# A change to a kernel

A Trainium2 kernel in raw Bass. Each change is traced through the code before it is run; then its result is given, and at the end why.

## The inputs

From the reference program:

~~~python
kernel_name = 'mk_hybrid_d2_jaxref_r8_3f3c28'
~~~

The reference program's inputs, by name, type and shape:

~~~text
L0_attn_a_x: float32 [4, 1024, 128]
L0_attn_a_W_in: float32 [128, 128]
L0_attn_a_b_in: float32 [128]
L0_attn_a_log_A: float32 [16, 8]
L0_attn_a_B_p: float32 [16, 8]
L0_attn_a_C_p: float32 [16, 8]
L0_attn_a_W_out: float32 [128, 128]
L0_attn_a_b_out: float32 [128]
L0_attn_a_gamma: float32 [128]
L0_attn_a_beta: float32 [128]
L0_attn_b_Wq: float32 [128, 128]
L0_attn_b_bq: float32 [128]
L0_attn_b_Wk: float32 [128, 128]
L0_attn_b_bk: float32 [128]
L0_attn_b_Wv: float32 [128, 128]
L0_attn_b_bv: float32 [128]
L0_ffn_gate: float32 [128, 8]
L0_ffn_experts_w1: float32 [8, 128, 512]
L0_ffn_experts_w2: float32 [8, 512, 128]
L0_ffn_experts_w3: float32 [8, 128, 512]
L1_attn_a_Wq: float32 [128, 128]
L1_attn_a_bq: float32 [128]
L1_attn_a_Wk: float32 [128, 128]
L1_attn_a_bk: float32 [128]
L1_attn_a_Wv: float32 [128, 128]
L1_attn_a_bv: float32 [128]
L1_attn_a_Wp: float32 [128, 128]
L1_attn_a_bp: float32 [128]
L1_attn_a_rel_bias_table: float32 [32, 16]
L1_attn_b_w_qkv: float32 [128, 3072]
L1_attn_b_w_out: float32 [1024, 128]
L1_attn_b_ln_g: float32 [128]
L1_attn_b_ln_b: float32 [128]
L1_attn_b_mem_beta: float32 [1, 16, 1, 1]
L1_ffn_w_router: float32 [128, 4]
L1_ffn_w_v: float32 [4, 128, 1024]
L1_ffn_w_proj: float32 [4, 512, 128]
~~~

## The kernel

This version passes the check below. Parts that the changes do not touch are left out, as marked.

~~~python
from contextlib import ExitStack
import concourse.bass as bass
from concourse import mybir
F32 = mybir.dt.float32
U32 = mybir.dt.uint32
I32 = mybir.dt.int32
ALU = mybir.AluOpType
ACT = mybir.ActivationFunctionType
AX_X = mybir.AxisListType.X
P = 128
BATCH, SEQ = 4, 1024
NT = BATCH * SEQ // P
CT = 4
CHUNK = CT * P
NC_ = NT // CT
EPS = 1e-5
class Scope:
    def __init__(self, nc, ctx, prefix):
        self.nc, self.ctx, self.prefix, self.sems = nc, ctx, prefix, []
    def sb(self, name, shape, dt=F32):
        return self.ctx.enter_context(self.nc.sbuf_tensor(f"{self.prefix}_{name}", shape, dt))
    def ps(self, name, shape, dt=F32):
# ... lines 23 to 29 left out
class Chain:
    def __init__(self, eng, sem, base=0):
        self.eng, self.sem, self.base, self.n = eng, sem, base, 0
    def mark(self, ins):
        self.n += 1
        return ins.then_inc(self.sem, 1)
    def wait(self):
        hold(self.eng, self.sem, self.base + self.n)
    def link(self, ins):
        self.mark(ins)
        self.wait()
# ... lines 41 to 45 left out
def bl(ap, n):
    return ap.unsqueeze(2).to_broadcast([ap.shape[0], ap.shape[1], n])
def tile_of(t, n):
    return t[:, bass.ds(n, 1), :].rearrange("p a d -> p (a d)")
def some(k):
    return not isinstance(k, int) or k > 0
def load_and_constants(nc, g, x):
    with ExitStack() as ctx:
# ... lines 54 to 57 left out
        with nc.Block() as block:
            @block.sync
            def _(sp):
                xs = x.rearrange("b (n p) d -> p (b n) d", p=P)
                for c in range(NC_):
                    sp.dma_start(g.X[:, CT * c:CT * c + CT, :], xs[:, CT * c:CT * c + CT, :]).then_inc(x_loaded, 16)
                g.load_weights(sp)
            @block.gpsimd
            def _(pool):
                nc.gpsimd.memset(g.ident[:], 0.0).then_inc(zeroed, 1)
                nc.gpsimd.memset(g.eps[:], EPS)
                nc.gpsimd.memset(g.ones[:], 1.0)
                nc.gpsimd.iota(g.iota8[:], pattern=[[1, 8]], base=0, channel_multiplier=0,
                               allow_small_or_imprecise_dtypes=True)
                pool.wait_ge(zeroed, 1)
                nc.gpsimd.affine_select(out=g.ident[:], in_=g.ident[:], compare_op=ALU.not_equal, fill=1.0,
                                        base=0, pattern=[[-1, P]], channel_multiplier=1)
            @block.vector
            def _(dve):
                dve.wait_ge(x_loaded, 16 * NC_)
                for n in range(NT):
                    last = nc.vector.bn_stats(raw[:, n, :], g.X[:, n, :])
                last.then_inc(stats_done, 1)
                dve.wait_ge(stats_done, 1)
                for n in range(NT):
                    nc.vector.bn_aggr(g.MV[:, n, :], raw[:, n, :])
# ... lines 84 to 90 left out
        self.std_ready, self.rs_ready = s.sem("std_ready"), s.sem("rs_ready")
# ... lines 92 to 106 left out
        last = nc.vector.bn_stats(raw[:, k, :], tile_of(g.X, c * CT + k))
    ch.link(last)
    for k in range(CT):
        last = nc.vector.bn_aggr(g.mv4[:, k, :], raw[:, k, :])
    ch.link(last)
    return nc.vector.tensor_copy(g.MV[:, bass.ds(c * CT, CT), :], g.mv4[:])
def ssm_layer(nc, g, w_in_t, b_in, log_a, b_p, c_p, w_out_t, b_out, gamma, beta):
    with ExitStack() as ctx:
# ... lines 115 to 129 left out
        setup, chain, e_ready = s.sem("setup"), s.sem("chain"), s.sem("e_ready")
        consts_ready = s.sem("consts_ready")
        xn_ready, xn_turned, xt_ready = s.sem("xn_ready"), s.sem("xn_turned"), s.sem("xt_ready")
# ... lines 133 to 135 left out
        with nc.Block() as block:
            @block.sync
            def _(sp):
                for dst, src in ((win[:], w_in_t), (wout[:], w_out_t),
                                 (cols[:, 0:1], b_in.rearrange("(p a) -> p a", a=1)),
                                 (cols[:, 1:2], log_a.rearrange("h (d a) -> (h d) a", a=1)),
                                 (cols[:, 2:3], b_p.rearrange("h (d a) -> (h d) a", a=1)),
                                 (cols[:, 3:4], c_p.rearrange("h (d a) -> (h d) a", a=1)),
                                 (rows[:, 0, :], gamma.partition_broadcast(P)),
                                 (rows[:, 1, :], beta.partition_broadcast(P))):
                    sp.dma_start(dst, src).then_inc(loaded, 16)
                for k in range(CT):
                    sp.dma_start(bo4[:, k, :], b_out.rearrange("(a n) -> a n", a=1)).then_inc(loaded, 16)
            @block.scalar
            def _(act):
                norm.act_std(act)
                act.wait_ge(loaded, 16 * 12)
                nc.scalar.activation(cols[:, 6:7], cols[:, 1:2], ACT.Exp).then_inc(e_ready, 1)
                act.wait_ge(consts_ready, 1)
                def incoming(c):
                    act.wait_ge(xn_turned, c + 1)
                    nc.scalar.activation(xt[:], ps_t[:], ACT.Copy).then_inc(xt_ready, 1)
                    act.wait_ge(h_ready, c + 1)
                    act.wait_ge(y_ready, c + 1)
                    nc.scalar.activation(bh[:], ps_h[:], ACT.Identity, bias=cols[:, 5:6], scale=cols[:, 2:3]).then_inc(bh_ready, 1)
                def outgoing(c):
                    act.wait_ge(mv_ready, c + 1)
                    nc.scalar.activation(so[:], mv[:, :, 1], ACT.Sqrt, bias=g.eps[:, 0:1]).then_inc(so_ready, 1)
                incoming(0)
                with act.Fori(1, NC_) as c:
                    incoming(c)
                    outgoing(c - 1)
                outgoing(NC_ - 1)
            @block.tensor
            def _(pe):
                pe.wait_ge(consts_ready, 1)
                with pe.Fori(0, NC_ // 2) as i:
                    for u in range(2):
                        c = i * 2 + u
                        pe.wait_ge(xn_ready, c + 1)
                        for k in range(CT):
                            last = nc.tensor.transpose(ps_t[:, k * P:k * P + P], norm.xn[:, k, :], g.ident[:])
                        last.then_inc(xn_turned, 1)
                        pe.wait_ge(xt_ready, c + 1)
                        pe.wait_ge(y_ready, c + 1)
                        nc.tensor.matmul(ps_h[:], win[:], xt[:], start=True, stop=True).then_inc(h_ready, 1)
                        pe.wait_ge(y_ready, c + 2)
                        pe.wait_ge(o_used, c + 1)
                        nc.tensor.matmul(ps_o[:].rearrange("p a b -> p (a b)"), g.ones[0:1, :], bo4[:].rearrange("p a b -> p (a b)"), start=True, stop=False, skip_group_check=True)
                        for k in range(CT):
                            last = nc.tensor.matmul(ps_o[:, k, :], y[:, u, k * P:k * P + P], woc[:], start=False, stop=True, skip_group_check=True)
                        last.then_inc(o_ready, 1)
            @block.vector
            def _(dve):
# ... lines 190 to 197 left out
                dve.sem_inc(y_ready, 1)
                dve.sem_inc(o_used, 1)
                dve.sem_inc(consts_ready, 1)
# ... lines 201 to 204 left out
                def outgoing(c):
# ... lines 206 to 221 left out
                    xc = g.X[:, bass.ds(c * CT, CT), :]
# ... lines 223 to 225 left out
                norm.dve_rows(0).then_inc(xn_ready, 1)
                scan(0, 0)
                with dve.Fori(0, NC_ // 2 - 1) as i:
                    for u in range(2):
                        c = i * 2 + (u + 1)
                        norm.dve_rows(c).then_inc(xn_ready, 1)
                        outgoing(c - 1)
                        scan(c, 1 - u)
                norm.dve_rows(NC_ - 1).then_inc(xn_ready, 1)
                outgoing(NC_ - 2)
# ... lines 236 to 248 stand in the diff
        s = Scope(nc, ctx, name)
        std, rstd = s.sb("std", [P, NT]), s.sb("rstd", [P, NT])
        xn = s.sb("xn", [P, NT, P])
        xt = s.sb("xt", [P, 4, CHUNK])
        lg = s.sb("logits", [P, NT, E])
# ... lines 254 to 260 stand in the diff
        keep, upto, rank = s.sb("keep", [P, E, NT]), s.sb("upto", [P, E, NT]), s.sb("rank", [P, E, NT])
        place = s.sb("place", [P, top, NT, E])
# ... lines 263 to 275 stand in the diff
        xs, xst = s.sb("xs", [P, XS, P]), s.sb("xst", [P, 2, P])
        sg, hid = s.sb("sg", [P, 2, CHUNK]), s.sb("hid", [P, 2, CHUNK])
        up_w = s.sb("up_w", [P, WS, 2 * CHUNK])
        ys = s.sb("ys", [P, YS, P])
        got = s.sb("got", [P, top, NT, P])
        raw = s.sb("raw", [P, NT, 6])
        xn_rows = nc.dram_tensor(f"{name}_x", (NT * P, P), F32).ap()
        y_rows = nc.dram_tensor(f"{name}_y", (K * P + SLOTS * P, P), F32).ap()
# ... lines 284 to 299 stand in the diff
        with nc.Block() as block:
            @block.sync
            def _(sp):
                rows = xn_rows.rearrange("(p n) d -> p n d", n=NT)
                for c in range(NC_):
                    sp.wait_ge(S["xn_ready"], c + 1)
                    sp.dma_start(rows[:, c * CT:c * CT + CT, :], xn[:, c * CT:c * CT + CT, :]).then_inc(S["xn_stored"], 16)
                sp.wait_ge(S["table_ready"], 1)
                for n in range(SLOTS):
                    e = nc.values_load(table_e[0:1, n:n + 1], engines=(mybir.EngineType.SP,), min_val=0, max_val=E - 1,
                                       skip_runtime_bounds_check_because="table_e counts the experts that end before a slot and is cut at E - 1 by VectorE")
                    if n >= WS:
                        sp.wait_ge(S["u_ready"], n - WS + 1)
                    for dst, src in up_of(up_w[:, n % WS, :], e):
# ... lines 314 to 323 stand in the diff
                nc.gpsimd.memset(later[:], -1.0).then_inc(S["made"], 1)
                nc.gpsimd.memset(keep[:], 1.0).then_inc(S["made"], 1)
                nc.gpsimd.memset(ones_bf[:], 1.0).then_inc(S["made"], 1)
                pool.wait_ge(S["made"], 3)
                nc.gpsimd.affine_select(out=later[:], in_=later[:], compare_op=ALU.is_ge, fill=0.0,
# ... lines 329 to 344 stand in the diff
                    if n >= XS:
                        pool.wait_ge(S["x_turned"], n - XS + 1)
                    nc.gpsimd.indirect_dma_start(out=xs[:, n % XS, :], out_offset=None, in_=xn_rows[:, :],
                                                 in_offset=bass.IndirectOffsetOnAxis(ap=token_at[:, n:n + 1], axis=0)).then_inc(xs_loaded[n % XS], 16)
                def scatter(n):
                    pool.wait_ge(S["y_copied"], n + 1)
                    nc.gpsimd.indirect_dma_start(out=y_rows[:, :], out_offset=bass.IndirectOffsetOnAxis(ap=result_at[:, n:n + 1], axis=0),
# ... lines 352 to 354 left out
                pool.wait_ge(S["place_ready"], 1)
# ... lines 356 to 359 left out
                for c in range(NC_):
                    if pool_adds(c):
                        if top == 2:
                            pool.wait_ge(S["first_added"], c + 1)
                            pool.wait_ge(S["weighted"], c + 1)
                        else:
                            pool.wait_ge(y_loaded[c], top * 16)
                        xc = g.X[:, c * CT:c * CT + CT, :]
                        nc.gpsimd.tensor_tensor(xc, xc, got[:, top - 1, c * CT:c * CT + CT, :], ALU.add).then_inc(S["x_ready"], 1)
            @block.scalar
            def _(act):
                nc.scalar.activation(std[:], g.MV[:, :, 1], ACT.Sqrt, bias=g.eps[:, 0:1]).then_inc(S["std_ready"], 1)
                act.wait_ge(S["made"], MADE)
                nc.scalar.activation(later_bf[:], later[:], ACT.Copy).then_inc(S["later_ready"], 1)
                for c in range(NC_):
                    act.wait_ge(S["xn_turned"], c + 1)
                    if c >= 4:
                        act.wait_ge(S["lg_ready"], c - 3)
                    nc.scalar.activation(xt[:, c % 4, :], ps[:, c % 4, :], ACT.Copy).then_inc(S["xt_ready"], 1)
# ... lines 379 to 384 stand in the diff
                def silu(n):
                    act.wait_ge(S["g_ready"], n + 1)
                    if n >= 2:
                        act.wait_ge(S["hid_ready"], n - 1)
                    nc.scalar.activation(sg[:, n % 2, :], ps[:, n % 2, :], ACT.Silu).then_inc(S["silu_ready"], 1)
# ... lines 390 to 395 left out
                if top == 2:
                    for c in range(NC_):
                        act.wait_ge(y_loaded[c], top * 16)
                        for t in range(c * CT, c * CT + CT):
                            last = nc.scalar.activation(got[:, 1, t, :], got[:, 1, t, :], ACT.Copy, scale=w_all[:, 1, t:t + 1])
                        last.then_inc(S["weighted"], 1)
            @block.tensor
            def _(pe):
                def turn(c):
                    pe.wait_ge(S["xn_ready"], c + 1)
                    if c >= 4:
                        pe.wait_ge(S["xt_ready"], c - 3)
                    for k in range(CT):
                        last = nc.tensor.transpose(ps[:, c % 4, k * P:k * P + P], xn[:, c * CT + k, :], g.ident[:])
                    last.then_inc(S["xn_turned"], 1)
                def logits(c):
                    pe.wait_ge(S["xt_ready"], c + 1)
                    for k in range(CT):
                        last = nc.tensor.matmul(ps_l[:, c * CT + k, :], xt[:, c % 4, k * P:k * P + P], gate_w[:], start=True, stop=True)
                    last.then_inc(S["lg_ready"], 1)
                pe.wait_ge(g.weights_loaded, weights)
                turn(0)
                turn(1)
                for c in range(2, NC_):
                    turn(c)
                    logits(c - 2)
                logits(NC_ - 2)
                logits(NC_ - 1)
# ... lines 424 to 436 stand in the diff
                        pe.wait_ge(S["xst_ready"], n)
                    nc.tensor.transpose(ps[:, 4, 0:P], xs[:, n % XS, :], g.ident[:]).then_inc(S["x_turned"], 1)
                def expert_of(n):
                    return nc.values_load(table_e[0:1, n:n + 1], engines=(mybir.EngineType.PE,), min_val=0, max_val=E - 1,
                                          skip_runtime_bounds_check_because="table_e counts the experts that end before a slot and is cut at E - 1 by VectorE")
# ... lines 442 to 452 left out
                pe.wait_ge(S["table_ready"], 1)
# ... lines 454 to 473 left out
            def _(dve):
                ch = Chain(dve, S["chain"])
                dve.wait_ge(S["std_ready"], 1)
                ch.link(nc.vector.reciprocal(rstd[:], std[:]))
                for c in range(NC_):
                    for t in range(c * CT, c * CT + CT):
# ... lines 480 to 491 stand in the diff
                    if r:
                        ch.link(nc.vector.scalar_tensor_tensor(lg[:], hot[:, 0], -3.0e38, ps_l, ALU.mult, ALU.add))
                    ch.link(nc.vector.tensor_reduce(best[:, r], here, AX_X, ALU.max))
                    ch.link(nc.vector.tensor_tensor(is_best[:], here, bl(best[:, r], E), ALU.is_equal))
# ... lines 496 to 507 stand in the diff
                total = upto[:, :, NT - 1]
                ch.link(nc.vector.tensor_scalar(tiles[:], total, 63.5, 1.0 / P, ALU.add, ALU.mult))
                ch.link(nc.vector.tensor_scalar(tiles[:], tiles[:], HALF, None, ALU.add))
                ch.link(nc.vector.tensor_scalar(tiles[:], tiles[:], HALF, None, ALU.subtract))
                ch.link(nc.vector.tensor_tensor_scan(done[:], g.ones[:, 0:E], tiles[:], 0.0, ALU.mult, ALU.add))
                nc.vector.tensor_tensor(rank[:], upto[:], ps_rank, ALU.add)
                ch.link(nc.vector.scalar_tensor_tensor(start[:], done[:], -63.5 / P, tiles[:], ALU.add, ALU.subtract))
                ch.link(nc.vector.scalar_tensor_tensor(rank[:], bl(start[:], NT), float(P), rank[:], ALU.mult, ALU.add))
                for r in range(top):
                    last = nc.vector.tensor_tensor(place[:, r], hot[:, r], rank[:].rearrange("p e t -> p t e"), ALU.mult)
                ch.link(last)
# ... lines 519 to 546 stand in the diff
                    ch.link(nc.vector.reciprocal(w_all[:, 0, :], wsum[:]))
                    ch.link(nc.vector.tensor_tensor(w_all[:, 1, :], w_all[:, 0, :], ex[:], ALU.mult))
                def hidden(n):
# ... lines 550 to 553 left out
                    nc.vector.tensor_tensor(hid[:, n % 2, :], sg[:, n % 2, :], ps[:, 2 + n % 2, :], ALU.mult).then_inc(S["hid_ready"], 1)
                def rows(n):
# ... lines 556 to 558 left out
                    nc.vector.tensor_copy(ys[:, n % YS, :], ps[:, 5, 0:P]).then_inc(S["y_copied"], 1)
# ... lines 560 to 563 left out
                rows(SLOTS - 1)
                def fold(c):
                    dve.wait_ge(y_loaded[c], top * 16)
                    if top == 2:
                        for t in range(c * CT, c * CT + CT):
                            last = nc.vector.scalar_tensor_tensor(g.X[:, t, :], got[:, 0, t, :], w_all[:, 0, t:t + 1], g.X[:, t, :], ALU.mult, ALU.add)
# ... lines 570 to 581 stand in the diff
                    for t in range(c * CT, c * CT + CT):
                        nc.vector.bn_aggr(g.MV[:, t, :], raw[:, t, :])
# ... lines 584 to 591 stand in the diff
    LM = 64
    RUN = SEQ // LM
    PER = P // RUN
    WIN = LM - PER
    with ExitStack() as ctx:
# ... lines 597 to 602 left out
        nmx, sums, rs = s.sb("nmx", [P, TB, 2]), s.sb("sums", [P, TB, 2]), s.sb("rs", [P, TB, 2])
        eq, ek = s.sb("eq", [P, 4, P]), s.sb("ek", [P, 4, P])
        kk, k3 = s.sb("kk", [P, 4, P]), s.sb("k3", [P, 4, P])
        bias = s.sb("bias", [P, 3 * P])
# ... lines 607 to 611 left out
        loaded, made, chain, spread = (s.sem(n) for n in ("loaded", "made", "chain", "spread"))
        xn_ready, turned, copied = s.sem("xn_ready"), s.sem("turned"), s.sem("copied")
# ... lines 614 to 616 left out
        o_ready, x_added = s.sem("o_ready"), s.sem("x_added")
# ... lines 618 to 620 left out
        with nc.Block() as block:
            @block.sync
            def _(sp):
                for i, (m, b) in enumerate(((wq, bq), (wk, bk), (wv, bv))):
                    sp.dma_start(w[:, i, :], m).then_inc(loaded, 16)
                    sp.dma_start(brow[:, i, :], b.rearrange("(a n) -> a n", a=1)).then_inc(loaded, 16)
            @block.gpsimd
            def _(pool):
                nc.gpsimd.memset(avg[:], 1.0 / RUN).then_inc(made, 1)
                pool.wait_ge(made, 1)
                nc.gpsimd.affine_select(out=avg[:], in_=avg[:], compare_op=ALU.is_ge, fill=0.0, base=RUN * WIN,
                                        pattern=[[-RUN, WIN + LM]], channel_multiplier=1).then_inc(made, 1)
                pool.wait_ge(made, 2)
                nc.gpsimd.affine_select(out=avg[:], in_=avg[:], compare_op=ALU.is_ge, fill=0.0, base=RUN - 1 - RUN * WIN,
                                        pattern=[[RUN, WIN + LM]], channel_multiplier=-1).then_inc(made, 1)
            @block.scalar
            def _(act):
# ... lines 638 to 641 left out
                def sequence(b, last):
                    for t in range(TB + 2):
                        n = b * TB + t
                        if t < TB:
# ... lines 646 to 649 left out
                            nc.scalar.activation(eq[:, t % 4, :], ps_qkv[:, t % 4, 0:P], ACT.Exp, bias=nmx[:, t, 0:1], accum_out=sums[:, t, 0:1]).then_inc(exp_ready, 1)
# ... lines 651 to 662 left out
            def _(pe):
                pe.wait_ge(loaded, 16 * 6)
                pe.wait_ge(made, 3)
                pe.sem_inc(acc_done, 4)
                nc.tensor.matmul(ps_lm[:, 0:3 * P], g.ones[0:1, :], brow[:].rearrange("p a b -> p (a b)"), start=True, stop=True).then_inc(spread, 1)
                pe.wait_ge(spread, 2)
                def turn(b, h):
                    pe.wait_ge(xn_ready, b * 2 + h + 1)
# ... lines 671 to 716 left out
            def _(dve):
                norm.dve_rstd(dve)
                dve.sem_inc(k3_ready, 4)
                dve.sem_inc(copied, 1)
                dve.wait_ge(spread, 1)
                nc.vector.tensor_copy(bias[:], ps_lm[:, 0:3 * P]).then_inc(spread, 1)
# ... lines 723 to 773 left out
def causal_layer(nc, g, wq, bq, wk, bk, wv, bv, wp, bp, table, wq_sw, bq_sw, wk_sw, bk_sw, rope, onehot):
    H, D = 16, 8
    TB = SEQ // P
# ... lines 777 to 785 left out
    BF = mybir.dt.bfloat16
    blocks = [(q4, kt) for q4 in range(2) for kt in range(4 * q4 + 4)]
    NB = len(blocks)
    NS = NB * G4
    ROWS = G4 * TB
    QUOTA = [2, 2, 2, 3, 4, 4, 4, 3, 2, 2, 2, 2]
    LAG = 3
# ... lines 793 to 799 left out
    def walk(turn_x=idle, project=idle, split=idle, values=idle, stack=idle, top=idle, join=idle, lower=idle,
# ... lines 801 to 814 left out
        def maxima(v, first, count):
            nonlocal n
            u, vb = v // NB + 1, v % NB
            base = sum(QUOTA[(i - LAG) % NB] for i in range(vb))
# ... lines 819 to 877 left out
    with ExitStack() as ctx:
# ... lines 879 to 907 left out
        ps = s.ps("ps", [P, 8, 512])
# ... lines 909 to 913 left out
        wide_made, std_ready, rs_ready = s.sem("wide_made"), s.sem("std_ready"), s.sem("rs_ready")
        filled, zeroed = s.sem("filled"), s.sem("zeroed")
        chain = s.sem("chain")
        xn_ready, xt_ready = s.sem("xn_ready"), s.sem("xt_ready")
# ... lines 918 to 925 left out
        y_copied, yy_ready, oT_ready, x_added = (s.sem(n) for n in ("y_copied", "yy_ready", "oT_ready", "x_added"))
# ... lines 927 to 932 left out
        with nc.Block() as block:
            @block.sync
            def _(sp):
# ... lines 936 to 981 left out
            def _(pool):
                nc.gpsimd.memset(zero_row, 0.0).then_inc(filled, 1)
                pool.wait_ge(filled, 1)
                nc.gpsimd.memset(table_sb[32:33, :], 1.0).then_inc(filled, 1)
                for k in range(3):
                    pool.wait_ge(filled, 2 + k)
                    nc.gpsimd.memset(stacks[64:KM, k, 1], 1.0).then_inc(filled, 1)
                pool.wait_ge(filled, 5)
                nc.gpsimd.memset(vp[:, :, :, :, D:D + 1], 1.0).then_inc(filled, 1)
                pool.wait_ge(filled, 6)
                nc.gpsimd.memset(m_far[:], NEG).then_inc(filled, 1)
            @block.scalar
            def _(act):
# ... lines 995 to 1047 left out
            def _(pe):
# ... lines 1049 to 1078 left out
                def top(u, t, n):
# ... lines 1080 to 1111 left out
                def products(u, bi):
                    u, bi = (u, bi - 1) if bi else (u - 1, NB - 1)
                    q4, kt = blocks[bi]
                    lo, _, hi = span(q4, kt)
# ... lines 1116 to 1150 left out
            def _(dve):
# ... lines 1152 to 1196 left out
                def top(u, t, n):
# ... lines 1198 to 1254 left out
def memory_layer(nc, g, wq, wq_sw, wk, wk_sw, wv, w_out, ln_g, ln_b, mem_beta, rope):
    H, D, SEG = 16, 64, 32
# ... lines 1257 to 1259 left out
    PB = QH // 2
    SCALE = D ** -0.5
    E1 = D + 1
    PR, NU, SC = 0, PB * E1, 2 * PB * E1
    N = W * NQ
    with ExitStack() as ctx:
# ... lines 1266 to 1292 left out
        ps = s.ps("ps", [P, 8, 512])
# ... lines 1294 to 1301 left out
        S = {n: s.sem(n) for n in names}
# ... lines 1303 to 1333 left out
        with nc.Block() as block:
            @block.sync
            def _(sp):
                for i, m in enumerate((wq, wq_sw, wk, wk_sw)):
                    sp.dma_start(w4[:, i], m.rearrange("d (n f) -> d n f", f=P)).then_inc(S["loaded"], 16)
                sp.dma_start(wv_s[:], wv).then_inc(S["loaded"], 16)
                sp.dma_start(wo[:], w_out.rearrange("(n f) d -> f n d", f=P)).then_inc(S["loaded"], 16)
                sp.dma_start(lncol[:, 0:1], ln_g.rearrange("(p a) -> p a", a=1)).then_inc(S["loaded"], 16)
                sp.dma_start(lncol[:, 1:2], ln_b.rearrange("(p a) -> p a", a=1)).then_inc(S["loaded"], 16)
                sp.dma_start(cs[:], rope).then_inc(S["loaded"], 16)
                sp.dma_start(gate[:, 0, :], mem_beta.rearrange("a h b c -> (a h b c)").partition_broadcast(P)).then_inc(S["loaded"], 16)
            @block.gpsimd
            def _(pool):
                nc.gpsimd.memset(mask[:], 0.0).then_inc(S["made"], 1)
                for b in range(BATCH):
                    pool.wait_ge(S["made"], b + 1)
                    nc.gpsimd.affine_select(out=mask[32 * b:32 * b + 32], in_=mask[32 * b:32 * b + 32], compare_op=ALU.is_ge, fill=-1.0e30,
                                            base=0, pattern=[[0, PB], [-1, SEG]], channel_multiplier=1).then_inc(S["made"], 1)
# ... lines 1352 to 1389 left out
            def _(act):
# ... lines 1391 to 1394 left out
                for c in range(2 * BATCH):
                    b, h = c // 2, c % 2
                    act.wait_ge(S["turned"], c + 1)
                    nc.scalar.activation(XT[:, h * 16:h * 16 + 16, b * SEG:b * SEG + SEG], b_a.rearrange("p (w t) -> p w t", t=SEG), ACT.Identity,
                                         scale=lncol[:, 0:1], bias=lncol[:, 1:2]).then_inc(S["xt_ready"], 1)
# ... lines 1400 to 1421 left out
            def _(pe):
# ... lines 1423 to 1452 left out
                def learn(j):
# ... lines 1454 to 1464 left out
                    for blk in range(PB):
                        for parity in range(2):
                            half = slice(D * parity, D * parity + D)
                            for b in range(BATCH):
                                tok = slice(SEG * b, SEG * b + SEG)
# ... lines 1470 to 1506 left out
                for c in range(2 * BATCH):
                    pe.wait_ge(S["xn_ready"], c + 1)
                    if c:
                        pe.wait_ge(S["xt_ready"], c)
# ... lines 1511 to 1513 left out
                pe.wait_ge(S["xt_ready"], 2 * BATCH)
                walk(lift=lift_in, project=project, learn=learn, recall=recall, weigh=weigh, turn=turn, add=add)
            @block.vector
            def _(dve):
# ... lines 1518 to 1522 left out
                for c in range(2 * BATCH):
                    if c:
                        dve.wait_ge(S["turned"], c)
                    norm.dve_rows(c).then_inc(S["xn_ready"], 1)
# ... lines 1527 to 1546 left out
                def recall(j):
# ... lines 1548 to 1551 left out
                    nc.vector.reciprocal(rd[:].rearrange("p (e k) -> p e k", e=2), prev_view[:, :, :, D]).then_inc(S["rd_ready"], 1)
# ... lines 1553 to 1562 left out
                    nc.vector.reciprocal(dn[:], dn[:]).then_inc(S["dn_ready"], 1)
# ... lines 1564 to 1575 left out
                    nc.vector.reciprocal(rs[:, r], rs[:, r]).then_inc(S["rsum_ready"], 1)
                def weigh(j):
# ... lines 1578 to 1581 left out
                    nc.vector.tensor_tensor(m2[:, j % 2], b_pv.rearrange("p (h d) -> p h d", h=QH), bl(rs[:, j % 2], D), ALU.mult).then_inc(S["m2_ready"], 1)
                def add(w, k):
# ... lines 1584 to 1588 left out
                    last.then_inc(S["x_ready"], 1)
                    if j == 3:
                        dve.wait_ge(S["x_ready"], w)
# ... lines 1592 to 1604 left out
def build(nc, a, out):
    with ExitStack() as ctx:
        s = Scope(nc, ctx, "g")
        g = Globals()
        g.X = s.sb("x", [P, NT, P])
# ... lines 1610 to 1612 left out
        g.stored = s.sem("stored")
        E0, E1 = a["L0_ffn_gate"].shape[1], a["L1_ffn_w_router"].shape[1]
# ... lines 1615 to 1624 left out
        def load_later_weights():
            s1 = Scope(nc, later_weights, "w1")
            wp, router = (s1.sb(n, sh) for n, sh in (("wproj", [P, E1, 4, P]), ("router", [P, E1])))
            later.update(wp=wp, router=router)
            with nc.Block() as block:
                @block.sync
                def _(sp):
                    for dst, src in ((router[:], a["L1_ffn_w_router"]), (wp[:], a["L1_ffn_w_proj"].rearrange("e (b i) d -> i e b d", i=P))):
# ... lines 1633 to 1646 stand in the diff
            lambda: landmark_layer(nc, g, *(a["L0_attn_b_" + n] for n in ("Wq", "bq", "Wk", "bk", "Wv", "bv"))),
            lambda: l0_experts("ffn1"),
# ... lines 1649 to 1655 stand in the diff
                first_weights.close()
# ... lines 1657 to 1667 stand in the diff
    T, D = 1024, 8
    inv = (1.0 / 10000.0 ** (np.arange(0, D, 2, dtype=np.float32) / D)).astype(np.float32)
    ang = (np.arange(T, dtype=np.float32)[None, :] * inv[:, None]).astype(np.float32)
    cos, sin = np.cos(ang), np.sin(ang)
    rope = np.stack([np.tile(np.concatenate([cos, cos]), (16, 1)), np.tile(np.concatenate([-sin, sin]), (16, 1))], 1)
# ... lines 1673 to 1691 left out
def kernel(**inputs):
# ... lines 1693 to 1696 left out
    laid = dict(inputs)
    for name in ("L0_attn_a_W_in", "L0_attn_a_W_out"):
        laid[name] = _np.asarray(inputs[name]).T
    for name in ("Wq", "bq", "Wk", "bk"):
        m = _np.asarray(inputs["L1_attn_a_" + name])
        laid["L1_attn_a_" + name + "_swapped"] = m.reshape(m.shape[:-1] + (16, 2, 4))[..., ::-1, :].reshape(m.shape)
    qkv = _np.asarray(inputs["L1_attn_b_w_qkv"])
    for i, side in enumerate("qk"):
        m = qkv[:, i * 1024:i * 1024 + 1024].reshape(128, 16, 32, 2)
# ... lines 1706 to 1711 stand in the diff
    arrays, aps = {}, {}
    for name in laid:
        arr = _np.ascontiguousarray(laid[name])
# ... lines 1715 to 1720 left out
~~~

## The check

Each version is built for the chip and then run in the instruction-level simulator with its race detector on. The run must end, and the outputs must be finite and agree with the reference within bounds. A version can fail by a data race, a semaphore race, a deadlock, NaN or inf, wrong values, a read of memory that it has not written, or a refusal by the build. The simulator fills memory that was never written with NaN and refuses most reads of bytes that still belong to an earlier tile.

## Change 1, to the kernel above

~~~diff
--- before.py
+++ after.py
@@ -236,13 +236,15 @@
                 scan(NC_ - 1, 1)
                 outgoing(NC_ - 1)
         s.clear()
-def expert_layer(nc, g, name, experts, top, weights, gate_w, up_of, down):
-    BF = mybir.dt.bfloat16
+def expert_layer(nc, g, name, experts, top, weights, gate_w, up_of, down, result=None):
+    BF, HF = mybir.dt.bfloat16, mybir.dt.float16
     IB = 4
     E = experts
     K = top * NT
     SLOTS = K + E
     HALF = 12582912.0
+    TOKENS = NT * P
+    MID = TOKENS // 2
     GROUPS = K // CT
     XS, YS, WS = 6, 4, 3
     with ExitStack() as ctx:
@@ -254,7 +256,7 @@
         best, is_best = s.sb("best", [P, 2, NT]), s.sb("is_best", [P, NT, E])
         first = s.sb("first", [P, NT])
         hot = s.sb("hot", [P, 2, NT, E])
-        hots = s.sb("hots", [P, E, NT], BF)
+        hots = s.sb("hots", [P, NT, E], BF)
         w_all, ex, wsum = s.sb("w_all", [P, 2, NT]), s.sb("ex", [P, NT]), s.sb("wsum", [P, NT])
         countdown = s.sb("countdown", [P, E])
         later, later_bf, ones_bf = s.sb("later", [P, P]), s.sb("later_bf", [P, P], BF), s.sb("ones_bf", [P, P], BF)
@@ -263,13 +265,14 @@
         tiles, done, start = s.sb("tiles", [P, E]), s.sb("done", [P, E]), s.sb("start", [P, E])
         dest, tile_no, row_no = s.sb("dest", [P, top, NT]), s.sb("tile_no", [P, top, NT]), s.sb("row_no", [P, top, NT])
         col_id, slot_id = s.sb("col_id", [P, P]), s.sb("slot_id", [P, SLOTS])
-        col_bf, slot_bf = s.sb("col_bf", [P, P], BF), s.sb("slot_bf", [P, SLOTS], BF)
-        p1, rp, ratio = s.sb("p1", [P, 1]), s.sb("rp", [P, 1]), s.sb("ratio", [P, K])
+        slot_hf = s.sb("slot_hf", [P, SLOTS], HF)
+        upper, code = s.sb("upper", [P, 1]), s.sb("code", [P, NT])
+        steps = s.sb("steps", [P, P])
         spare_row = s.sb("spare_row", [P, SLOTS])
-        oh_row = s.sb("oh_row", [P, K, P], BF)
-        oh_ab = s.sb("oh_ab", [P, K, 2, SLOTS], BF)
-        sums = s.sb("sums", [P, 2, SLOTS])
-        late, tok, yrow, spare = (s.sb(n, [P, SLOTS]) for n in ("late", "tok", "yrow", "spare"))
+        signs = s.sb("signs", [P, K, P], HF)
+        coded = s.sb("coded", [P, K, SLOTS], HF)
+        sums, codes = s.sb("sums", [P, top, SLOTS]), s.sb("codes", [P, top, SLOTS])
+        held, past_mid, tok, second, spare = (s.sb(n, [P, SLOTS]) for n in ("held", "past_mid", "tok", "second", "spare"))
         token_at, result_at = s.sb("token_at", [P, SLOTS], U32), s.sb("result_at", [P, SLOTS], U32)
         past, slot_e = s.sb("past", [1, SLOTS, E]), s.sb("slot_e", [1, SLOTS])
         table_e = s.sb("table_e", [1, SLOTS], I32)
@@ -284,16 +287,17 @@
         ps = s.ps("ps", [P, 8, 512])
         ps_l = ps[:, 6, 0:NT * E].rearrange("p (t e) -> p t e", e=E)
         ps_rank, ps_count = (ps[:, 7, i * NT * E:(i + 1) * NT * E].rearrange("p (e t) -> p e t", e=E) for i in range(2))
-        names = ("std_ready", "made", "later_ready", "ids_ready", "chain", "xn_ready", "xn_stored", "xn_turned", "xt_ready",
-                 "lg_ready", "hots_ready", "ranks_ready", "gap_ready", "ex_ready", "oh_ready", "oha_ready", "oh_summed", "table_ready", "place_ready",
+        ps_sums, ps_codes = (ps[:, b, 0:top * SLOTS].rearrange("p (r n) -> p r n", r=top) for b in (6, 7))
+        names = ("std_ready", "made", "steps_made", "later_ready", "ids_ready", "chain", "xn_ready", "xn_stored", "xn_turned", "xt_ready",
+                 "lg_ready", "hots_ready", "ranks_ready", "gap_ready", "ex_ready", "tiles_ready", "signs_ready", "coded_ready", "summed", "sums_ready", "codes_ready", "experts_ready", "table_ready", "place_ready",
                  "x_turned", "xst_ready", "g_ready", "u_ready", "silu_ready", "hid_ready", "y_ready", "y_copied",
-                 "first_added", "weighted", "x_ready")
+                 "first_added", "weighted", "x_ready", "x_added")
         S = {n: s.sem(n) for n in names}
         xs_loaded = [s.sem(f"xs_loaded{k}") for k in range(XS)]
         up_loaded = [s.sem(f"up_loaded{k}") for k in range(WS)]
         y_stored = [s.sem(f"y_stored{k}") for k in range(YS)]
         y_loaded = [s.sem(f"y_loaded{c}") for c in range(NC_)]
-        MADE = 11
+        MADE = 14
         up_loads = len(up_of(up_w[:, 0, :], 0))
         def pool_adds(c):
             return top == 2 or c % 2 == 1
@@ -314,10 +318,18 @@
                         sp.dma_start(dst, src).then_inc(up_loaded[n % WS], 16)
                 for k in range(YS):
                     sp.wait_ge(y_stored[k], len(range(k, SLOTS, YS)) * 16)
-                results = y_rows[0:K * P, :].rearrange("(p r n) d -> p r n d", r=top, n=NT)
+                results = y_rows[0:K * P, :].rearrange("(r p n) d -> p r n d", r=top, n=NT)
                 for c in range(NC_):
                     for r in range(top):
                         sp.dma_start(got[:, r, c * CT:c * CT + CT, :], results[:, r, c * CT:c * CT + CT, :]).then_inc(y_loaded[c], 16)
+                if result is not None:
+                    for c in range(NC_):
+                        if pool_adds(c):
+                            sp.wait_ge(S["x_ready"], c + 1 if top == 2 else c // 2 + 1)
+                        else:
+                            sp.wait_ge(S["x_added"], c // 2 + 1)
+                        sp.dma_start(result[:, c * CT:c * CT + CT, :], g.X[:, c * CT:c * CT + CT, :]).then_inc(g.stored, 16)
+                    sp.wait_ge(g.stored, NC_ * 16)
             @block.gpsimd
             def _(pool):
                 approx = dict(allow_small_or_imprecise_dtypes=True)
@@ -329,16 +341,20 @@
                                         base=0, pattern=[[-1, P]], channel_multiplier=1).then_inc(S["made"], 1)
                 nc.gpsimd.memset(keep[:, :, 0:1], 0.0).then_inc(S["made"], 1)
                 nc.gpsimd.iota(countdown[:], pattern=[[-1, E]], base=E, channel_multiplier=0, **approx).then_inc(S["made"], 1)
-                nc.gpsimd.iota(col_id[:], pattern=[[1, P]], base=0, channel_multiplier=0, **approx).then_inc(S["made"], 1)
+                nc.gpsimd.iota(col_id[:], pattern=[[1, P]], base=-P // 2, channel_multiplier=0, **approx).then_inc(S["made"], 1)
                 nc.gpsimd.iota(slot_id[:], pattern=[[1, SLOTS]], base=0, channel_multiplier=0, **approx).then_inc(S["made"], 1)
-                nc.gpsimd.iota(p1[:], pattern=[[0, 1]], base=1, channel_multiplier=1, **approx).then_inc(S["made"], 1)
-                nc.gpsimd.iota(ratio[:], pattern=[[1, K]], base=1, channel_multiplier=0, **approx).then_inc(S["made"], 1)
-                nc.gpsimd.iota(spare_row[:], pattern=[[P, SLOTS]], base=K * P, channel_multiplier=1, **approx).then_inc(S["made"], 1)
-                pool.wait_ge(S["ids_ready"], 1)
-                for i in range(GROUPS):
-                    group = slice(i * CT, i * CT + CT)
-                    pool.wait_ge(S["oh_ready"], i + 1)
-                    nc.gpsimd.tensor_tensor(oh_ab[:, group, 1, :], oh_ab[:, group, 0, :], bl(ratio[:, group], SLOTS), ALU.mult).then_inc(S["oha_ready"], 1)
+                nc.gpsimd.iota(code[:], pattern=[[1, NT]], base=-MID, channel_multiplier=NT, **approx).then_inc(S["made"], 1)
+                nc.gpsimd.iota(spare_row[:], pattern=[[P, SLOTS]], base=K * P - MID, channel_multiplier=1, **approx).then_inc(S["made"], 1)
+                nc.gpsimd.memset(upper[:], 0.0).then_inc(S["made"], 1)
+                nc.gpsimd.memset(steps[:], 0.0).then_inc(S["made"], 1)
+                pool.wait_ge(S["made"], 12)
+                nc.gpsimd.memset(upper[P // 2:P, :], 1.0).then_inc(S["made"], 1)
+                for n, (fill, base) in enumerate(((0.5, 0), (-0.5, -1), (0.5, P - 1))):
+                    steps_made = nc.gpsimd.affine_select(out=steps[:], in_=steps[:], compare_op=ALU.not_equal, fill=fill,
+                                                         base=base, pattern=[[-1, P]], channel_multiplier=1)
+                    steps_made.then_inc(S["steps_made"], 1)
+                    pool.wait_ge(S["steps_made"], n + 1)
+                pool.sem_inc(S["made"], 1)
                 pool.wait_ge(S["xn_stored"], NC_ * 16)
                 pool.wait_ge(S["table_ready"], 1)
                 def gather(n):
@@ -379,6 +395,10 @@
                 if top == 2:
                     act.wait_ge(S["gap_ready"], 1)
                     nc.scalar.activation(ex[:], wsum[:], ACT.Exp).then_inc(S["ex_ready"], 1)
+                act.wait_ge(S["tiles_ready"], 1)
+                row_all = row_no[:].rearrange("p r t -> p (r t)")
+                for k in range(K):
+                    nc.scalar.activation(signs[:, k, :], col_id[:], ACT.Sign, scale=-1.0, bias=row_all[:, k:k + 1]).then_inc(S["signs_ready"], 1)
                 def turned_rows(n):
                     act.wait_ge(S["x_turned"], n + 1)
                     nc.scalar.activation(xst[:, n % 2, :], ps[:, 4, 0:P], ACT.Copy).then_inc(S["xst_ready"], 1)
@@ -424,13 +444,15 @@
                 pe.wait_ge(S["later_ready"], 1)
                 pe.wait_ge(S["made"], MADE)
                 pe.wait_ge(S["hots_ready"], 1)
-                nc.tensor.matmul(ps[:, 7, NT * E:2 * NT * E], ones_bf[:], hots[:].rearrange("p e t -> p (e t)"), start=True, stop=True)
-                nc.tensor.matmul(ps[:, 7, 0:NT * E], later_bf[:], hots[:].rearrange("p e t -> p (e t)"), start=True, stop=True).then_inc(S["ranks_ready"], 1)
-                for i in range(GROUPS):
-                    pe.wait_ge(S["oha_ready"], i + 1)
-                    for k in range(i * CT, i * CT + CT):
-                        last = nc.tensor.matmul(ps[:, 6, 0:2 * SLOTS], oh_row[:, k, :], oh_ab[:, k].rearrange("p a n -> p (a n)"), start=(k == 0), stop=(k == K - 1))
-                last.then_inc(S["oh_summed"], 1)
+                nc.tensor.matmul(ps[:, 7, NT * E:2 * NT * E], ones_bf[:], hots[:].rearrange("p t e -> p e t"), start=True, stop=True)
+                nc.tensor.matmul(ps[:, 7, 0:NT * E], later_bf[:], hots[:].rearrange("p t e -> p e t"), start=True, stop=True).then_inc(S["ranks_ready"], 1)
+                for k in range(K):
+                    pe.wait_ge(S["signs_ready"], k + 1)
+                    pe.wait_ge(S["coded_ready"], k + 1)
+                    last = nc.tensor.matmul(ps_sums[:, k // NT, :], signs[:, k, :], coded[:, k, :], start=(k % NT == 0), stop=(k % NT == NT - 1))
+                last.then_inc(S["summed"], 1)
+                pe.wait_ge(S["sums_ready"], 1)
+                nc.tensor.matmul(ps[:, 7, 0:top * SLOTS], steps[:], sums[:].rearrange("p r n -> p (r n)"), start=True, stop=True).then_inc(S["codes_ready"], 1)
                 def turn_rows(n):
                     pe.wait_ge(xs_loaded[n % XS], (n // XS + 1) * 16)
                     if n:
@@ -480,12 +502,8 @@
                         last = nc.vector.tensor_scalar(xn[:, t, :], g.X[:, t, :], g.MV[:, t, 0:1], rstd[:, t:t + 1], ALU.subtract, ALU.mult)
                     last.then_inc(S["xn_ready"], 1)
                 dve.wait_ge(S["made"], MADE)
-                nc.vector.tensor_scalar(col_bf[:], col_id[:], -63.5, None, ALU.add)
-                nc.vector.tensor_copy(slot_bf[:], slot_id[:])
-                ch.link(nc.vector.reciprocal(rp[:], p1[:]))
-                ch.mark(nc.vector.tensor_scalar(ratio[:], ratio[:], rp[:, 0:1], None, ALU.mult))
-                ch.wait()
-                dve.sem_inc(S["ids_ready"], 1)
+                nc.vector.tensor_copy(slot_hf[:], slot_id[:])
+                ch.link(nc.vector.tensor_scalar(code[:], code[:], upper[:, 0:1], None, ALU.add))
                 dve.wait_ge(S["lg_ready"], NC_)
                 for r in range(top):
                     here = lg[:] if r else ps_l
@@ -496,12 +514,11 @@
                     ch.link(nc.vector.tensor_tensor(is_best[:], is_best[:], bc(countdown[:], NT), ALU.mult))
                     ch.link(nc.vector.tensor_reduce(first[:], is_best[:], AX_X, ALU.max))
                     ch.link(nc.vector.tensor_tensor(hot[:, r], bc(countdown[:], NT), bl(first[:], E), ALU.is_equal))
-                by_expert = hots[:].rearrange("p e t -> p t e")
                 if top == 2:
-                    nc.vector.tensor_tensor(by_expert, hot[:, 0], hot[:, 1], ALU.add).then_inc(S["hots_ready"], 1)
+                    nc.vector.tensor_tensor(hots[:], hot[:, 0], hot[:, 1], ALU.add).then_inc(S["hots_ready"], 1)
                     nc.vector.tensor_tensor(wsum[:], best[:, 1], best[:, 0], ALU.subtract).then_inc(S["gap_ready"], 1)
                 else:
-                    nc.vector.tensor_copy(by_expert, hot[:, 0]).then_inc(S["hots_ready"], 1)
+                    nc.vector.tensor_copy(hots[:], hot[:, 0]).then_inc(S["hots_ready"], 1)
                 flat = lambda ap: ap.rearrange("p e t -> p (e t)")
                 dve.wait_ge(S["ranks_ready"], 1)
                 ch.link(nc.vector.tensor_tensor_scan(flat(upto[:]), flat(keep[:]), flat(ps_count), 0.0, ALU.mult, ALU.add))
@@ -519,28 +536,29 @@
                 ch.link(nc.vector.tensor_reduce(dest[:], place[:], AX_X, ALU.add))
                 ch.link(nc.vector.tensor_scalar(tile_no[:], dest[:], 1.0 / P, HALF, ALU.mult, ALU.add))
                 ch.link(nc.vector.tensor_scalar(tile_no[:], tile_no[:], HALF, None, ALU.subtract))
-                ch.link(nc.vector.scalar_tensor_tensor(row_no[:], tile_no[:], -float(P), dest[:], ALU.mult, ALU.add))
-                tile_all, row_all = (t[:].rearrange("p r t -> p (r t)") for t in (tile_no, row_no))
-                for i in range(GROUPS):
-                    for k in range(i * CT, i * CT + CT):
-                        nc.vector.tensor_scalar(oh_ab[:, k, 0, :], slot_bf[:], tile_all[:, k:k + 1], p1[:, 0:1], ALU.is_equal, ALU.mult)
-                        last = nc.vector.tensor_scalar(oh_row[:, k, :], col_bf[:], row_all[:, k:k + 1], None, ALU.is_equal)
-                    last.then_inc(S["oh_ready"], 1)
+                nc.vector.scalar_tensor_tensor(row_no[:], tile_no[:], -float(P), dest[:], ALU.mult, ALU.add).then_inc(S["tiles_ready"], 1)
+                tile_all = tile_no[:].rearrange("p r t -> p (r t)")
+                for k in range(K):
+                    nc.vector.tensor_scalar(coded[:, k, :], slot_hf[:], tile_all[:, k:k + 1], code[:, k % NT:k % NT + 1], ALU.is_equal, ALU.mult).then_inc(S["coded_ready"], 1)
                 ch.link(nc.vector.tensor_tensor(past[:], bl(slot_id[0:1, :], E), bc(done[0:1], SLOTS), ALU.is_ge))
                 ch.link(nc.vector.tensor_reduce(slot_e[:], past[:], AX_X, ALU.add))
-                ch.link(nc.vector.tensor_scalar(table_e[:], slot_e[:], float(E - 1), None, ALU.min))
-                dve.wait_ge(S["oh_summed"], 1)
-                ch.link(nc.vector.tensor_copy(sums[:], ps[:, 6, 0:2 * SLOTS].rearrange("p (a n) -> p a n", a=2)))
+                nc.vector.tensor_scalar(table_e[:], slot_e[:], float(E - 1), None, ALU.min).then_inc(S["experts_ready"], 1)
+                dve.wait_ge(S["summed"], 1)
+                nc.vector.tensor_copy(sums[:], ps_sums).then_inc(S["sums_ready"], 1)
+                dve.wait_ge(S["codes_ready"], 1)
+                ch.link(nc.vector.tensor_copy(codes[:], ps_codes))
                 if top == 2:
-                    nc.vector.tensor_scalar(late[:], sums[:, 1], NT + 0.5, -float(NT), ALU.is_ge, ALU.mult)
-                ch.link(nc.vector.scalar_tensor_tensor(tok[:], sums[:, 0], float(NT), sums[:, 1], ALU.mult, ALU.add))
+                    ch.link(nc.vector.tensor_tensor(held[:], codes[:, 0], codes[:, 1], ALU.add))
+                else:
+                    ch.link(nc.vector.tensor_copy(held[:], codes[:, 0]))
+                ch.link(nc.vector.tensor_scalar(past_mid[:], held[:], 0.0, -1.0, ALU.is_gt, ALU.mult))
+                ch.link(nc.vector.scalar_tensor_tensor(tok[:], held[:], float(MID), past_mid[:], ALU.add, ALU.add))
+                nc.vector.tensor_copy(token_at[:], tok[:]).then_inc(S["table_ready"], 1)
+                ch.link(nc.vector.scalar_tensor_tensor(spare[:], held[:], 0.0, spare_row[:], ALU.is_equal, ALU.mult))
                 if top == 2:
-                    ch.link(nc.vector.tensor_tensor(tok[:], tok[:], late[:], ALU.add))
-                nc.vector.tensor_scalar(token_at[:], tok[:], -float(NT + 1), 0.0, ALU.add, ALU.max).then_inc(S["table_ready"], 1)
-                nc.vector.scalar_tensor_tensor(spare[:], sums[:, 1], 0.0, spare_row[:], ALU.is_equal, ALU.mult)
-                ch.link(nc.vector.scalar_tensor_tensor(yrow[:], sums[:, 0], float(K), sums[:, 1], ALU.mult, ALU.add))
-                ch.link(nc.vector.tensor_scalar(yrow[:], yrow[:], -float(K + 1), None, ALU.add))
-                nc.vector.tensor_tensor(result_at[:], yrow[:], spare[:], ALU.max).then_inc(S["place_ready"], 1)
+                    ch.link(nc.vector.tensor_scalar(second[:], codes[:, 1], 0.0, float(TOKENS), ALU.not_equal, ALU.mult))
+                    ch.link(nc.vector.tensor_tensor(tok[:], tok[:], second[:], ALU.add))
+                nc.vector.tensor_tensor(result_at[:], tok[:], spare[:], ALU.add).then_inc(S["place_ready"], 1)
                 if top == 2:
                     dve.wait_ge(S["ex_ready"], 1)
                     ch.link(nc.vector.tensor_scalar_add(wsum[:], ex[:], 1.0))
@@ -570,12 +588,12 @@
                         last.then_inc(S["first_added"], 1)
                     elif not pool_adds(c):
                         xc = g.X[:, c * CT:c * CT + CT, :]
-                        ch.mark(nc.vector.tensor_tensor(xc, xc, got[:, 0, c * CT:c * CT + CT, :], ALU.add))
+                        nc.vector.tensor_tensor(xc, xc, got[:, 0, c * CT:c * CT + CT, :], ALU.add).then_inc(S["x_added"], 1)
                 def measure(c):
                     if pool_adds(c):
                         dve.wait_ge(S["x_ready"], c + 1 if top == 2 else c // 2 + 1)
                     else:
-                        ch.wait()
+                        dve.wait_ge(S["x_added"], c // 2 + 1)
                     for t in range(c * CT, c * CT + CT):
                         last = nc.vector.bn_stats(raw[:, t, :], g.X[:, t, :])
                     ch.link(last)
@@ -584,8 +602,10 @@
                 fold(0)
                 for c in range(1, NC_):
                     fold(c)
-                    measure(c - 1)
-                measure(NC_ - 1)
+                    if result is None:
+                        measure(c - 1)
+                if result is None:
+                    measure(NC_ - 1)
         s.clear()
 def landmark_layer(nc, g, wq, bq, wk, bk, wv, bv):
     TB = SEQ // P
@@ -1633,14 +1653,12 @@
                         sp.dma_start(dst, src).then_inc(g.weights_loaded, 16)
         load_and_constants(nc, g, a["L0_attn_a_x"])
         def l0_experts(name):
-            def up_of(buf, e):
-                return [(buf[:, i * 512:i * 512 + 512], a["L0_ffn_experts_" + n][bass.ds(e, 1)].rearrange("e h i -> h (e i)")) for i, n in enumerate(("w1", "w3"))]
+            up_of = lambda buf, e: [(buf, a["experts_up"][bass.ds(e, 1)].rearrange("e h i -> h (e i)"))]
             expert_layer(nc, g, name, E0, 2, 16 * 2, gate, up_of, lambda e, j: tile_of(w2[:, :, j, :], e))
-        def l1_experts(name):
+        def l1_experts(name, result=None):
             wp, router = later["wp"], later["router"]
-            def up_of(buf, e):
-                return [(buf, a["L1_ffn_w_v"][bass.ds(e, 1)].rearrange("e d h -> d (e h)"))]
-            expert_layer(nc, g, name, E1, 1, 16 * 4, router, up_of, lambda e, j: tile_of(wp[:, :, j, :], e))
+            up_of = lambda buf, e: [(buf, a["L1_ffn_w_v"][bass.ds(e, 1)].rearrange("e d h -> d (e h)"))]
+            expert_layer(nc, g, name, E1, 1, 16 * 4, router, up_of, lambda e, j: tile_of(wp[:, :, j, :], e), result)
         layers = [
             lambda: ssm_layer(nc, g, *(a["L0_attn_a_" + n] for n in ("W_in", "b_in", "log_A", "B_p", "C_p", "W_out", "b_out", "gamma", "beta"))),
             lambda: l0_experts("ffn0"),
@@ -1649,7 +1667,7 @@
             lambda: causal_layer(nc, g, *(a["L1_attn_a_" + n] for n in ("Wq", "bq", "Wk", "bk", "Wv", "bv", "Wp", "bp", "rel_bias_table", "Wq_swapped", "bq_swapped", "Wk_swapped", "bk_swapped")), a["rope_a"], a["buckets"]),
             lambda: l1_experts("ffn2"),
             lambda: memory_layer(nc, g, a["wq_halves"], a["wq_swapped"], a["wk_halves"], a["wk_swapped"], a["wv"], *(a["L1_attn_b_" + n] for n in ("w_out", "ln_g", "ln_b", "mem_beta")), a["rope_b"]),
-            lambda: l1_experts("ffn3"),
+            lambda: l1_experts("ffn3", out.rearrange("b (n p) d -> p (b n) d", p=P)),
         ]
         for n in range(len(layers)):
             if n == 4:
@@ -1657,11 +1675,6 @@
                 load_later_weights()
             layers[n]()
         later_weights.close()
-        with nc.Block() as block:
-            @block.sync
-            def _(sp):
-                sp.dma_start(out.rearrange("b (n p) d -> p (b n) d", p=P), g.X[:]).then_inc(g.stored, 16)
-                sp.wait_ge(g.stored, 16)
 def shape_constants():
     import math
     import numpy as np
@@ -1706,6 +1719,8 @@
         laid["w" + side + "_halves"] = m.transpose(0, 1, 3, 2).reshape(128, 1024)
         laid["w" + side + "_swapped"] = m[..., ::-1].transpose(0, 1, 3, 2).reshape(128, 1024)
     laid["wv"] = qkv[:, 2048:]
+    laid["experts_up"] = _np.concatenate([_np.asarray(inputs["L0_ffn_experts_w" + n]) for n in "13"], -1)
+    del laid["L0_ffn_experts_w1"], laid["L0_ffn_experts_w3"]
     del laid["L1_attn_b_w_qkv"]
     laid["rope_a"], laid["buckets"], laid["rope_b"] = shape_constants()
     nc = _bacc.Bacc("TRN2", target_bir_lowering=False, num_devices=1)
~~~

### Trace

1. Hunks in order.
- `expert_layer` gains `result`, `HF`, `TOKENS` = 4096, `MID` = 2048.
- `hots` becomes [P, NT, E].
- New tiles: `slot_hf`, `upper`, `code`, `steps`, `signs`, `coded`, `sums`, `codes`, `held`, `past_mid`, `second`.
- Views `ps_sums` (bank 6) and `ps_codes` (bank 7); new semaphores; `MADE` 11 → 14.
- SP: `results` laid out `(r p n)`; chunked output stores gated by `x_ready`/`x_added`.
- Pool: new iotas, `upper`, `steps`; the `oh_ab` loop is removed.
- ACT: K `Sign` activations into `signs`.
- PE: permuted `hots` operand; sums loop; `steps` matmul.
- DVE: `slot_hf`, `code`, `coded`, decoding; `table_e` now increments `experts_ready`.
- `fold`/`measure` use `x_added`; `measure` is skipped for the last layer.
- `build`/`kernel`: one `experts_up` DMA; the final store block is removed.

2. `made` count on Pool. Three memsets give 3, the `later` select 4, `keep` column 5, `countdown` 6, `col_id` 7, `slot_id` 8, `code` 9, `spare_row` 10, `upper` 11, `steps` 12. `pool.wait_ge(S["made"], 12)` therefore needs all twelve, which orders both zero fills before their overwrites. The half memset of `upper` gives 13 and `pool.sem_inc` gives 14 = `MADE`.

3. Can 14 be reached early? Consumers wait for the full total of 14, which needs both the `upper` memset and the `sem_inc`. The `sem_inc` stands behind `pool.wait_ge(S["steps_made"], 3)`, and each select waits for its predecessor. No wait asks for 13. The wait for 12 precedes both later increments. This closes.

4. `steps` values. Expression base + p − j, filled where zero: 0.5 at j = p, −0.5 at j = p − 1, 0.5 at p = 0, j = 127. The matmul gives out[j] = 0.5·sums[j] − 0.5·sums[j+1], and out[127] = 0.5·sums[127] + 0.5·sums[0].

5. Decoding. The removed line compared `row_no` with `col_id − 63.5` for col 0..127, so row = m − 63.5. New `col_id` = j − 64, so `signs`[j] = sign(m − j + 0.5): +1 for j ≤ m, −1 above, never 0. One entry with code c: out[m] = 0.5c + 0.5c = c for m < 127, and other rows cancel. For j = 127: signs[0] = +1 always, signs[127] = +1 only if m = 127, so out = c or 0. The identity holds.

6. Precision of `code`. `code` = n + 32p − 2048, plus 1 for p ≥ 64: range −2048..−1 and 1..2048, never zero, all exact in fp16. Sums of 128 such entries stay under 2^18, exact in fp32 PSUM. `tok` = held + 2048 − (held > 0): p = 0, n = 0 gives 0; p = 64, n = 0 gives 1 + 2048 − 1 = 2048; p = 127, n = 31 gives 4095. That matches `(p n)` in `xn_rows`. An empty row gives tok 2048, a written row; `result_at` = 2048 + (K·P − 2048 + 128n + p), a unique spare row. With top 2, `second` adds 4096, matching `(r p n)`.

7. PSUM banks. `ps_sums` width is 2·(64 + E) ≤ 512 for modest E. At k = 32, `start=True` clears the bank's bits after group r = 0 has ended at k = 31. The Trainium skill, "PSUM — Partial Sum Buffer", states that only bits are cleared and the data stays readable, so group 0 survives. The last reads of `ps_l` in bank 6 are chained before `tiles_ready`, behind which ACT signals `signs_ready`, and before `coded_ready`; the matmuls wait on `signs_ready` and `coded_ready`. The reads of bank 7 (`ps_count`, `ps_rank`) complete under `ch.link` counts and precede the `sums` copy that signals `sums_ready`. `codes` is read behind `codes_ready`.

8. DVE neighbours. `slot_hf` is followed by many links before `coded`. `tile_no` is linked before `coded` reads it; `row_no` reaches ACT through `tiles_ready`. The removed Pool loop took `ids_ready`, `oh_ready` and `oha_ready` with it, and no wait on them remains printed.

9. `table_e`. Before: `ch.link(...tensor_scalar(table_e...))`, so DVE itself waited for the write before `token_at` signalled `table_ready`. Now: `.then_inc(S["experts_ready"], 1)`, and no printed line waits on `experts_ready`. SP and PE read `table_e` by `values_load` after `wait_ge(S["table_ready"], 1)`. Is the write still ordered? Between it and the `table_ready` increment DVE issues the `sums` copy, waits on `codes_ready` (PE, after `sums_ready` from that later DVE instruction), and passes four `ch.link` waits on later DVE instructions. The skill's PSUM page calls the VectorE queue strict FIFO, and "VectorE: DVE Perf Modes" says one intervening DVE op or a semaphore removes the stale read. The completion of later instructions has been waited on, so the order holds transitively.

10. `tok` with top 2. The sequence is `tensor_copy(token_at, tok).then_inc(table_ready)` (reads `tok`), linked `spare`, linked `second`, then `tensor_tensor(tok, tok, second)` writes `tok`. Two links on later instructions of the same FIFO queue lie between the read and the overwrite. `result_at` reads `tok` and `spare` after links. With top 1, `spare` is linked directly before. No hazard.

11. Output stores, layer ffn3 (top 1). Even c: DVE adds, `x_added` counts 1..4 for c = 0, 2, 4, 6; SP waits c//2 + 1. Odd c: Pool adds, `x_ready` counts 1..4 for c = 1, 3, 5, 7; the wait c//2 + 1 gives 1, 2, 3, 4. Each semaphore has one producer. For `x_ready`, each Pool instruction completes only when all eight cores finish, and each core takes them in order. Eight DMAs give `stored` 128 = `NC_ * 16`, waited in full. `measure` for ffn2 waits on `x_added` identically, replacing `ch.mark`/`ch.wait` as a pair, so the chain count stays consistent.

12. Operands and space. The matmuls take fp16 × fp16, and fp32 `steps` × fp32 `sums`. `hots` is read as `p e t` with partition dim 0 and a strided free pattern of NT·E elements, in the order `ps_rank` expects. `Sign` takes a [P,1] fp32 bias and immediate scale; the Trainium skill lists sign among the table functions. `signs` replaces `oh_row` at equal size, `coded` is half of `oh_ab`, `steps` adds 512 B: SBUF shrinks. New semaphores number about nine more per layer. `experts_up` concatenates on the last axis to [E, h, 1024], matching `up_w` width 2·CHUNK; `up_loads` is derived, now 1. `GROUPS` and `ids_ready` remain defined. The expert loop's waits (lines 442–473) are left out.

13. Weighing. Counts agree, the decoding is exact, and no certain fault was found. The riskiest access is the `values_load` of `table_e`, which lost its `ch.link`; it is closed by `wait_ge(S["table_ready"], 1)` behind the later linked DVE instructions. Next come the permuted `hots` operand and the `Sign` activation at build. The version is expected to pass, with a data race on `table_e` as the likeliest alternative.

Verdict before the run: it passes the check (chance of passing: 70 in 100).

### Result

The version failed with a data race.

~~~text
RaceCondition: Serialization hazard (Pool instruction with Q7 core 0 writing SBUF partitions 64-79 then Pool instruction with Q7 core 4 writing SBUF partitions 64-79): the earlier instruction is Pool instruction #23 and engine Pool is only synchronized with Pool instructions through #22 when the current instruction issues; two Q7 cores both reading, or both writing, the same 16 SBUF partitions at the same time can corrupt data and hang the Pool engine (seen on trn2 hardware). Make the Pool engine wait for the earlier instruction's completion before it issues the current one.
Earlier instruction:
I-1445 :  PL Memset wait:S[ffn0_made]>=12 out=[dt.float32@ffn0_upper_set+64:[[1, 64], [1, 1]]] mode=Const constant=1065353216  update:S[ffn0_made]++1
Current instruction:
I-1446 :  PL TensorScalarAffineSelect out=[dt.float32@ffn0_steps_set:[[128, 128], [1, 128]]] in=[R[Pool_val_1056964608_1447], dt.float32@ffn0_steps_set:[[128, 128], [1, 128]]] base=0 pattern=[[-1, 128]] channel_multiplier=1 compare_op=AluOpType.not_equal fill_value=nan  update:S[ffn0_steps_made]++1
~~~

## Trying a fix

The earlier instruction, I-1445, is the half memset `upper[P // 2:P, :]`; its operand starts at partition 64, so Q7 core 0 writes partitions 64-79. The current one, I-1446, is the first `affine_select` on all of `steps`, where core 4 writes 64-79. The change added both. `pool.wait_ge(S["made"], 12)` stands before the memset and covers only the twelve increments up to the zero fill of `steps`; the memset's own increment is the thirteenth, and Pool does not wait for it before the select. The tiles differ, but the hazard concerns two cores on the same partitions. A repair can put a wait for 13 between the two. The waits on `steps_made` come after the first select, too late. The printed Pool memsets and selects at nonzero start partitions in `causal_layer` and `memory_layer` are already separated by waits.

~~~diff
--- before.py
+++ after.py
@@ -350,4 +350,5 @@
                 pool.wait_ge(S["made"], 12)
                 nc.gpsimd.memset(upper[P // 2:P, :], 1.0).then_inc(S["made"], 1)
+                pool.wait_ge(S["made"], 13)
                 for n, (fill, base) in enumerate(((0.5, 0), (-0.5, -1), (0.5, P - 1))):
                     steps_made = nc.gpsimd.affine_select(out=steps[:], in_=steps[:], compare_op=ALU.not_equal, fill=fill,
~~~

Thirteen increments are issued before the new wait, so it can be met, and it holds the first select until the shifted memset has completed. The later `sem_inc` still brings the total to `MADE`, 14, and is ordered after this wait. No space or semaphore is added. The remaining risk is a second fault that the early stop hid, in the `Sign` activations, the decoding or the chunked stores; the counts and values traced there hold, so passing is likely. Chance of passing: 86 in 100.

The patched version passed the check.

The run confirms that the wait for 13 closes the reported hazard and that no second fault shows in the simulator; the patched version was not run on a chip. The patch cures the fault and gives up only the overlap of the half memset with the first `steps` select. "already separated by waits" reaches too far for the `mask` select at b = 3, since the lines after it are left out. No other printed place needs mending.

## Why change 1 failed

The deciding rule comes from the message: two Q7 cores both reading, or both writing, the same 16 partitions at the same time is a hazard on the Pool engine.

The Trainium skill, "GPSIMD Engine Reference", agrees that consecutive Pool instructions are no barrier between cores.

Before the change, the printed Pool instructions of `expert_layer` all started at partition 0, and `causal_layer` fenced `table_sb[32:33, :]` with waits on `filled`.

The message reports corruption and hangs seen on trn2. This kernel was not run on a chip.

The trace in hindsight. Step 3 touched the spot and closed it: "No wait asks for 13. The wait for 12 precedes both later increments. This closes." Its count for the consumers of `made` is right, but it did not ask whether Pool neighbours on different tensors need an order. No step compared the partition range of `upper[P // 2:P, :]` with that of the `steps` select behind it.

The printed code gave the sign: `memory_layer` waits on `made` before each `mask[32 * b:32 * b + 32]` select.

Step 1 lists `sums` among the new tiles, but `sums` stood there before as `[P, 2, SLOTS]` and was only reshaped. Step 12's "about nine more" semaphores is wrong: nine names were added and three removed, six net. Step 9 cites a same-engine DVE finding for reads by SP and PE, which it does not cover.

The `table_e` lines that step 13 ranked riskiest stand unchanged in the patched version. The race detector accepted them; on a chip, not run.

To carry over. When a change leaves two Pool compute instructions whose operands start at different partitions, look for 16 partitions that different Q7 cores would both read or both write. Where there are any, check that Pool waits for the earlier instruction's completion before it issues the later one, even when they work on different tensors.
